# A change to a kernel

A Trainium2 kernel in raw Bass. Each change is traced through the code before it is run; then its result is given, and at the end why.

## The inputs

From the reference program:

~~~python
kernel_name = 'mk_macaron_d1_jaxref_r8_c8e553'
~~~

The reference program's inputs, by name, type and shape:

~~~text
L0_attn_x: float32 [4, 1024, 128]
L0_attn_W_disp: float32 [128, 256]
L0_attn_W_val: float32 [128, 128]
L0_attn_rel_pos_emb: float32 [64, 16]
L0_attn_W_strain: float32 [16, 16]
L0_attn_W_pos: float32 [16, 16]
L0_attn_W_bond: float32 [16, 1]
L0_attn_W_dmg: float32 [16, 16]
L0_attn_b_dmg: float32 [16]
L0_attn_W_dmg_out: float32 [16, 1]
L0_attn_b_dmg_out: float32 [1]
L0_attn_W_cproj: float32 [128, 128]
L0_ffn_rms_w: float32 [128]
L0_ffn_gate_w: float32 [8, 128]
L0_ffn_W1: float32 [8, 128, 512]
L0_ffn_b1: float32 [8, 512]
L0_ffn_W2: float32 [8, 512, 128]
L0_ffn_b2: float32 [8, 128]
~~~

## The kernel

This version passes the check below. Parts that the changes do not touch are left out, as marked.

~~~python
import concourse.bass as bass
from concourse import mybir
from contextlib import ExitStack
def prog(nc, x, W_disp, W_val, rel_pos_emb, W_strain, W_pos, W_bond, W_dmg, b_dmg, W_dmg_out,
         b_dmg_out, W_cproj, rms_w, gate_w, W1, b1, W2, b2, out):
    fp32 = mybir.dt.float32
    i32 = mybir.dt.int32
    u32 = mybir.dt.uint32
    ALU = mybir.AluOpType
    ACT = mybir.ActivationFunctionType
    AX = mybir.AxisListType
    B, T, D = x.shape
    HORIZON, BD = rel_pos_emb.shape
    H = W_disp.shape[1] // BD
    HS = D // H
    P = 128
    TILES = B * T // P
    TB = T // P
    HH = P // BD
    HALVES = H // HH
    BANK = 512
    NB = T // BANK
    OFFS = 16
    GROUPS = HORIZON // OFFS
    PAD = 16
    LTW = GROUPS * T + HORIZON
    BANDW = P + HORIZON
    LN_EPS = 1e-5
    RMS_EPS = 1e-6
    E, _, FF = W1.shape
    FC = FF // P
    SORTED = TILES + E
    UNROLL = 8
    LOOPS = SORTED // UNROLL - 1
    UNITS = 2 * B
    QUADS = 16
    SKEWS = 16
    ctx = ExitStack()
    with ctx:
        def sb(name, shape, dt=fp32):
            return ctx.enter_context(nc.sbuf_tensor(name, shape, dt))
        def pb(name, cols):
            return ctx.enter_context(nc.psum_tensor(name, [P, cols], fp32))
        def sem(name):
            return ctx.enter_context(nc.semaphore(name))
        def window(first, dims):
            return bass.AP(tensor=first.tensor, offset=first.offset, ap=[first.ap[0]] + dims)
        X = sb("X", [P, TILES, D])
        YT = sb("YT", [P, B * T])
        A = [sb(f"A{i}", [P, 4, T]) for i in range(4)]
        DQ, BQ = A[0:2], A[2:4]
        DPAD = [sb(f"DPAD{i}", [P, PAD + T]) for i in range(2)]
        SPAD = sb("SPAD", [P, PAD + T])
        LTF = [sb("LT0", [P, LTW]), sb("LT1", [P, LTW])]
        LT = [lt[:, 0:GROUPS * T].rearrange("p (g t) -> p g t", g=GROUPS) for lt in LTF]
        R = sb("R", [P, 4 * T + 4 * HH * HORIZON + 2 * 2 * HH * BANDW])
        WFF = R
        W1S = R[:, 0:E * FF].rearrange("p (e f) -> p e f", e=E)
        W2AT = E * FF
        W2S = R[:, W2AT:W2AT + E * FF].rearrange("p (e c d) -> p e c d", e=E, c=FC)
        SPAREAT = 2 * E * FF
        SPARE = R[:, SPAREAT:SPAREAT + UNROLL * (D + 1)]
        SPAREN = SPARE.rearrange("p (n d) -> p n d", d=D + 1)
        LTSF = R[:, 0:GROUPS * T]
        LTS = LTSF.rearrange("p (g s) -> p g s", g=GROUPS)
        WT = [R[:, GROUPS * T + i * HH * HORIZON:GROUPS * T + (i + 1) * HH * HORIZON].rearrange(
            "p (h j) -> p h j", h=HH) for i in range(4)]
        BWAT = GROUPS * T + 4 * HH * HORIZON
        BWF = [R[:, BWAT + i * 2 * HH * BANDW:BWAT + (i + 1) * 2 * HH * BANDW].rearrange(
            "p (i c) -> p i c", i=2) for i in range(2)]
        BW = [bw.rearrange("p i (h c) -> p i h c", h=HH) for bw in BWF]
        VGAP = 48
        VF = sb("V", [P, TB * 4 * VGAP])
        V = VF[:, :].rearrange("p (n q c) -> p n q c", n=TB, q=4)
        RD = sb("RD", [P, T])
        SPREAD = RD[:, :].rearrange("p (n j h) -> p n j h", j=OFFS, h=HH)
        M4 = sb("M4", [P, GROUPS, TB, HH])
        M8 = sb("M8", [P, TB, HH])
        UID = LTF[0][:, 0:TILES * (D + 1)].rearrange("p (n d) -> p n d", d=D + 1)
        U = UID[:, :, 0:D]
        YG = LTF[1][:, 0:TILES * D].rearrange("p (n d) -> p n d", d=D)
        B1S = YT
        B2S = RD
        AF = [A[i // 2][:, 2 * (i % 2):2 * (i % 2) + 2, :].rearrange("p i t -> p (i t)") for i in range(8)]
        NSQ = [AF[6][:, 0:T].rearrange("p (n d) -> p n d", d=D),
               AF[7][:, 0:T].rearrange("p (n d) -> p n d", d=D)]
        UT = [AF[2][:, 0:T], AF[3][:, 0:T]]
        GT = [AF[5][:, i * TILES * E:(i + 1) * TILES * E].rearrange("p (n e) -> p n e", e=E)
              for i in range(8)]
        XS = [AF[4][:, i * (D + 1):(i + 1) * (D + 1)] for i in range(UNROLL)]
        XST = [AF[6][:, i * P:(i + 1) * P] for i in range(2)]
        HB = [AF[7][:, i * FF:(i + 1) * FF] for i in range(2)]
        HS_ = [AF[0][:, i * FF:(i + 1) * FF] for i in range(2)]
        HST = [AF[1][:, i * FF:(i + 1) * FF] for i in range(2)]
        YB = [AF[6][:, (2 + i) * D:(3 + i) * D] for i in range(4)]
        STAT = AF[4][:, 1040:1040 + 6 * TILES].rearrange("p (k n) -> p k n", k=6)
        POS = AF[4][:, 1232:1264].bitcast(u32)
        SCORE = AF[4][:, 1264:1296]
        SMALL = AF[4][:, 1296:1344].rearrange("p (k e) -> p k e", k=6)
        CNTI = AF[4][:, 1344:1352].bitcast(i32)
        EIDF = AF[4][:, 1352:1392]
        EID = AF[4][:, 1392:1432].bitcast(i32)
        ONES = AF[4][:, 1536:1536 + P]
        TRI = AF[4][:, 1664:1664 + P]
        COLS = sb("COLS", [P, E + 1])
        GATEW = sb("GATEW", [P, E])
        IT = sb("IT", [P, 4], i32)
        ITF = sb("ITF", [P, 4])
        COL = sb("COL", [P, 128])
        CMASK = sb("CMASK", [P, HORIZON + 48])
        IDENT = sb("IDENT", [P, P])
        SELROW = sb("SELROW", [P, P])
        WSEL = sb("WSEL", [P, 2, 4, 32])
        BDMG = sb("BDMG", [P, 1])
        BOUTH = sb("BOUTH", [P, 1])
        PCOL = sb("PCOL", [P, HORIZON])
        G0 = sb("G0", [P, 2])
        F = sb("F", [P, HALVES, 2, P])
        WVAL = sb("WVAL", [P, D])
        WC = sb("WC", [P, HALVES, D])
        scratch = AF[0].bitcast(i32)
        COLI = scratch[:, 0:128]
        COLSI = scratch[:, 128:256]
        COLBI = scratch[:, 256:384]
        CMI = scratch[:, 384:384 + HORIZON + 48]
        COLH = AF[1][:, 0:128]
        COLB = AF[1][:, 128:256]
        WDISP = AF[7][:, T:T + HALVES * P]
        WDT = AF[7][:, T + 2 * P:T + 4 * P].rearrange("p (h c) -> p h c", h=HALVES)
        BDW = AF[7][:, T + 4 * P:T + 6 * P].rearrange("p (k c) -> p k c", k=2)
        ROWS = AF[6][0:E + 1, T:T + D]
        WREP = AF[6][:, T + 128:T + 160].rearrange("p (k c) -> p k c", k=2)
        REL = AF[6][0:HORIZON, T + 160:T + 176]
        RELT = AF[6][0:BD, T + 176:T + 240]
        WPOS = AF[6][0:BD, T + 240:T + 256]
        WPOSR = AF[6][0:BD, T + 256:T + 384].rearrange("p (h c) -> p h c", h=HH)
        WCOL = AF[6][:, T + 384:T + 386]
        BOUT = AF[6][:, T + 386:T + 387]
        CT = pb("CT", T)
        ACC = [pb("ACC0", T), pb("ACC1", T)]
        SP, SD, SB = CT, ACC[0], ACC[1]
        MX = [pb("MX0", BANK), pb("MX1", BANK)]
        xs_d = nc.dram_tensor("sorted_tokens", (SORTED * P, D + 1), fp32, kind="Internal").ap()
        ys_d = nc.dram_tensor("expert_outputs", (B * T + UNROLL * P, D), fp32, kind="Internal").ap()
        flat_d = nc.dram_tensor("exponentials", (P, LTW), fp32, kind="Internal").ap()
        band_d = nc.dram_tensor("band", (TB, P, HH * BANDW), fp32, kind="Internal").ap()
# ... lines 147 to 178 left out
        y_loaded = [sem(f"y_loaded{i}") for i in range(B)]
        x_arrived = [sem(f"x_arrived{i}") for i in range(UNROLL)]
        y_stored = [sem(f"y_stored{i}") for i in range(4)]
        x_turned = sem("x_turned")
# ... lines 183 to 194 left out
        g0_ready = sem("g0_ready")
        band_cleared = sem("band_cleared")
        bond_proj_done = sem("bond_proj_done")
        damage_proj_done = sem("damage_proj_done")
# ... lines 199 to 204 left out
        d_used = sem("d_used")
        b_used = sem("b_used")
        tanh_done = sem("tanh_done")
        logits_ready = sem("logits_ready")
        max_turned = sem("max_turned")
        max_part = sem("max_part")
        max_final = sem("max_final")
        max_done = sem("max_done")
        max_spread = sem("max_spread")
        shifted = sem("shifted")
        exp_done = sem("exp_done")
        flat_written = sem("flat_written")
        skewed = sem("skewed")
        v_done = sem("v_done")
        v_ready = sem("v_ready")
        den_done = sem("den_done")
        recip_done = sem("recip_done")
        lts_turned = sem("lts_turned")
        wt_ready = sem("wt_ready")
        band_written = [sem(f"band_written{i}") for i in range(4)]
        bw_loaded = [sem(f"bw_loaded{i}") for i in range(2)]
        num_done = sem("num_done")
        o_ready = sem("o_ready")
        cproj_done = sem("cproj_done")
        x_added = sem("x_added")
        out_stored = sem("out_stored")
        def known(u):
            return isinstance(u, int)
        def lag(m):
            return OFFS * (m // 4) + m % 4
        def negated(m):
            return m % 4 == 3
        def columns(m, half):
            return slice(max(lag(m), half * BANK), (half + 1) * BANK)
        def later(sem_name, engine, ph, i, c, back):
            if ph > 0 or not isinstance(i, int) or UNROLL * i + c - back >= 0:
                engine.wait_ge(sem_name, ph * SORTED + UNROLL * i + c - back + 1)
        def slots(engine, slot):
            for i in (0, None, LOOPS):
                held = {}
                if i is None:
                    with engine.Fori(1, LOOPS) as i:
                        for c in range(1, UNROLL + 1):
                            slot(i, c, held)
                else:
                    for c in range(1 if i else -2, UNROLL + 1):
                        slot(i, c, held)
        def inside(i, c):
            return not isinstance(i, int) or 0 <= UNROLL * i + c < SORTED
        def experts_of(engine, i, c, held):
            for t in (c + 1, c - 1):
                if inside(i, t) and t not in held:
                    held[t] = engine.value_load(EID[0:1, bass.ds(UNROLL * i + t, 1)], min_val=0, max_val=E - 1)
            return held.get(c + 1), held.get(c - 1)
        block = ctx.enter_context(nc.Block())
        WL = 16 * (1 + 5 * HH + 4 + 2 * HH)
        @block.sync
        def _(sp):
            for b in range(B):
                sp.dma_start(X[:, b * TB:(b + 1) * TB, :],
                             x[b].rearrange("(n p) d -> p n d", p=P)).then_inc(x_loaded[b], 16)
                if b == 0:
                    sp.dma_start(ROWS[0:E, :], gate_w).then_inc(rows_loaded, 16)
                    sp.dma_start(ROWS[E:E + 1, :], rms_w.unsqueeze(0)).then_inc(rows_loaded, 16)
            sp.wait_ge(spare_ready, 1)
            def clear_sorted():
                sp.dma_start(xs_d.rearrange("(g p n) d -> p g (n d)", p=P, n=UNROLL),
                             SPARE.unsqueeze(1).broadcast_to([P, SORTED // UNROLL, UNROLL * (D + 1)])
                             ).then_inc(xs_cleared, 16)
            def load_experts():
                sp.dma_start(W1S, W1.rearrange("e d f -> d e f")).then_inc(ffn_loaded, 16)
                for e in range(E):
                    sp.dma_start(W2S[:, e, :, :], W2[e].rearrange("(c f) d -> f c d", c=FC)
                                 ).then_inc(ffn_loaded, 16)
                sp.dma_start(B1S[:, :], b1.rearrange("e f -> (e f)").partition_broadcast(P)
                             ).then_inc(ffn_loaded, 16)
                sp.dma_start(B2S[:, :], b2.rearrange("e d -> (e d)").partition_broadcast(P)
                             ).then_inc(ffn_loaded, 16)
            clear_sorted()
            load_experts()
            sp.dma_start(WDISP, W_disp).then_inc(w_loaded, 16)
            for h in range(HH):
                rows = slice(h * BD, (h + 1) * BD)
                sp.dma_start(WREP[rows, 0, :], W_strain).then_inc(w_loaded, 16)
                sp.dma_start(WREP[rows, 1, :], W_dmg).then_inc(w_loaded, 16)
                sp.dma_start(WCOL[rows, 0:1], W_bond).then_inc(w_loaded, 16)
                sp.dma_start(WCOL[rows, 1:2], W_dmg_out).then_inc(w_loaded, 16)
                sp.dma_start(BDMG[rows, :], b_dmg.unsqueeze(1)).then_inc(w_loaded, 16)
            sp.dma_start(REL, rel_pos_emb).then_inc(w_loaded, 16)
            sp.dma_start(WPOS, W_pos).then_inc(w_loaded, 16)
# ... lines 295 to 297 left out
            for hh in range(HALVES):
                for h in range(HH):
                    row = 32 * (h % 4) + 16 * (h // 4)
                    first = (hh * HH + h) * HS
                    sp.dma_start(WC[row:row + HS, hh, :], W_cproj[first:first + HS, :]).then_inc(w_loaded, 16)
            def sorted_tiles(ph):
                sp.wait_ge(scattered, 16 * TILES * (ph + 1))
                for c in range(UNROLL):
                    sp.dma_start(XS[c], xs_d[c * P:(c + 1) * P, :]).then_inc(x_arrived[c], 16)
                with sp.Fori(0, LOOPS) as i:
                    for c in range(UNROLL):
                        sp.wait_ge(y_stored[c % 4], 16 * ((SORTED // 4) * ph + 2 * i + c // 4 + 1))
                        sp.dma_start(XS[c], xs_d[bass.ds((UNROLL * i + UNROLL + c) * P, P), :]
                                     ).then_inc(x_arrived[c], 16)
                for k in range(4):
                    sp.wait_ge(y_stored[k], 16 * (SORTED // 4) * (ph + 1))
                for b in range(B):
                    sp.dma_start(YG[:, b * TB:(b + 1) * TB, :],
                                 ys_d[b * T:(b + 1) * T, :].rearrange("(n p) d -> p n d", p=P)
                                 ).then_inc(y_loaded[b], 16)
            sorted_tiles(0)
            clear_sorted()
            sp.dma_start(band_d.rearrange("n s c -> s n c"),
                         VF[:, :].unsqueeze(1).broadcast_to([P, TB, HH * BANDW])).then_inc(band_cleared, 16)
            def bands(v, hh):
                sp.wait_ge(exp_done, v + 1)
                if not (known(v) and v == 0):
                    sp.wait_ge(lts_turned, TB * v)
                sp.dma_start(flat_d, LTF[hh][:, :]).then_inc(flat_written, 16)
                sp.wait_ge(flat_written, 16 * (v + 1))
                skew = bass.AP(tensor=flat_d.tensor, offset=0,
                               ap=[[HH * LTW + 1, OFFS], [LTW, HH], [T + OFFS, GROUPS], [1, T]])
                sp.dma_start(LTS, skew).then_inc(skewed, 16)
                for op in ("w0", "w1", "w2", "w3", "r0", "w4", "w5", "r1", "w6", "w7", "r2", "r3"):
                    n = int(op[1])
                    if op[0] == "w":
                        sp.wait_ge(wt_ready, TB * v + n + 1)
                        to = bass.AP(tensor=band_d.tensor, offset=n * P * HH * BANDW,
                                     ap=[[HH * BANDW + 1, P], [BANDW, HH], [1, HORIZON]])
                        sp.dma_start(to, WT[n % 4]).then_inc(band_written[n % 4], 16)
                    else:
                        for blk in (2 * n, 2 * n + 1):
                            sp.wait_ge(band_written[blk % 4], 16 * (2 * v + blk // 4 + 1))
                        if not (known(v) and v == 0 and n < 2):
                            sp.wait_ge(num_done, 4 * v + n - 1)
                        if known(v) and v == 0 and n == 0:
                            sp.wait_ge(xs_cleared, 32)
                        sp.dma_start(BWF[n % 2], band_d[2 * n:2 * n + 2].rearrange("i s c -> s i c")
                                     ).then_inc(bw_loaded[n % 2], 16)
            def store(b):
                sp.wait_ge(ffn_added, B + b + 1)
                sp.dma_start(out[b].rearrange("(n p) d -> p n d", p=P),
                             X[:, b * TB:(b + 1) * TB, :]).then_inc(out_stored, 16)
            for v in range(UNITS):
                bands(v, v % 2)
            sp.wait_ge(num_done, 4 * UNITS)
            sp.wait_ge(x_added, 2 * UNITS)
            load_experts()
            sorted_tiles(1)
            for b in range(B):
                store(b)
            sp.wait_ge(out_stored, 16 * B)
        @block.gpsimd
        def _(pool):
# ... lines 362 to 365 left out
            pool.iota(COLBI, [[1, 8], [0, 16]], base=0, channel_multiplier=0).then_inc(pool_const, 1)
            pool.iota(CMI, [[1, HORIZON + 48]], base=-48, channel_multiplier=0).then_inc(pool_const, 1)
            pool.wait_ge(spare_cleared, 1)
            pool.iota(SPAREN[:, :, D:D + 1].bitcast(i32), [[P, UNROLL]], base=B * T, channel_multiplier=1
                      ).then_inc(spare_ready, 1)
            def scatter(ph):
                pool.wait_ge(norm_ready, 2 * B * ph + 1)
                pool.iota(UID[:, :, D:D + 1].bitcast(i32), [[P, TILES]], base=0, channel_multiplier=1
                          ).then_inc(numbered, 1)
                pool.wait_ge(numbered, ph + 1)
                pool.wait_ge(route_ready, ph + 1)
                pool.wait_ge(xs_cleared, 16 * (ph + 1))
                for n in range(TILES):
                    pool.indirect_dma_start(
                        out=xs_d, out_offset=bass.IndirectOffsetOnAxis(POS[:, n:n + 1], 0),
                        in_=UID[:, n, :], in_offset=None).then_inc(scattered, 16)
            def outputs(ph):
                for t in range(SORTED):
                    pool.wait_ge(y_ready, SORTED * ph + t + 1)
                    pool.indirect_dma_start(
                        out=ys_d, out_offset=bass.IndirectOffsetOnAxis(XS[t % UNROLL][:, D:D + 1].bitcast(u32), 0),
                        in_=YB[t % 4], in_offset=None).then_inc(y_stored[t % 4], 16)
            scatter(0)
            outputs(0)
            def difference(u, hh, m):
                if m == 0:
                    pool.wait_ge(dpad_ready, 2 * u + 2)
                if not (known(u) and u == 0 and m < 2):
                    pool.wait_ge(d_used, QUADS * u + m - 1)
                lo = lag(m)
                n = 3 if m == 0 else 4
                past = window(DPAD[hh][:, PAD - 12:PAD - 11], [[4, n], [1, T - lo]])
                now = window(DPAD[hh][:, PAD + lo:PAD + lo + 1], [[0, n], [1, T - lo]])
                one, other = (now, past) if negated(m) else (past, now)
                pool.tensor_tensor(DQ[m % 2][:, 0:n, lo:T], one, other, ALU.subtract).then_inc(diff_d, 1)
            for u in (0, 1):
# ... lines 402 to 410 left out
        def _(act):
            def squares(r, b):
                act.wait_ge(norm_centred, B * r + b + 1)
                act.activation(NSQ[b % 2], U[:, b * TB:(b + 1) * TB, :], ACT.Square).then_inc(norm_squares, 1)
            def roots(r, b):
                act.wait_ge(norm_args, B * r + b + 1)
                cols = slice(b * TB, (b + 1) * TB)
                act.activation(STAT[:, 5, cols], STAT[:, 2, cols], ACT.Sqrt).then_inc(norm_roots, 1)
            def norm(r, after):
                for b in range(B + 2):
                    if b < B:
                        squares(r, b)
                    if 1 <= b <= B:
                        roots(r, b - 1)
                    if b >= 2:
                        after(b - 2)
            def evacuate(ph, b):
                act.wait_ge(u_transposed, 2 * B * ph + b + 1)
                if b >= 2:
                    act.wait_ge(gate_logits, B * ph + b - 1)
                act.activation(UT[b % 2], ACC[b % 2][:, :], ACT.Copy).then_inc(u_evacuated, 1)
# ... lines 432 to 434 left out
                def slot(i, c, held):
                    if inside(i, c + 1):
                        later(biased, act, ph, i, c + 1, 0)
                        later(h_turned, act, ph, i, c + 1, 2)
                        act.activation(HS_[(c + 1) % 2], HB[(c + 1) % 2], ACT.Silu).then_inc(silu_done, 1)
                    if inside(i, c):
                        later(h_turned, act, ph, i, c, 0)
                        later(down_done, act, ph, i, c, 2)
                        act.activation(HST[c % 2], ACC[0][:, (c % 2) * BANK:(c % 2 + 1) * BANK], ACT.Copy
                                       ).then_inc(ht_ready, 1)
# ... lines 445 to 448 left out
            def tokens(b):
                act.wait_ge(u_transposed, B + b + 1)
                act.activation(YT[:, b * T:(b + 1) * T], ACC[b % 2][:, :], ACT.Copy).then_inc(yt_ready, 1)
            norm(1, tokens)
            act.wait_ge(weights_ready, 6)
            act.activation(G0[:, 0:1], BDMG[:, :], ACT.Gelu).then_inc(g0_ready, 1)
            act.activation(G0[:, 1:2], PCOL[:, HORIZON - 1:HORIZON], ACT.Gelu).then_inc(g0_ready, 1)
            def gelu_damage(u, m):
                act.wait_ge(diff_d, QUADS * u + m + 1)
                quad = DQ[m % 2][:, 0:3 if m == 0 else 4, lag(m):T]
                act.activation(quad, quad, ACT.Gelu, bias=BDMG[:, :], scale=-1.0 if negated(m) else 1.0
                               ).then_inc(gelu_d, 1)
            def gelu_bond(u, m):
                act.wait_ge(diff_b, QUADS * u + m + 1)
                quad = BQ[m % 2][:, 0:3 if m == 0 else 4, lag(m):T]
                act.activation(quad, quad, ACT.Gelu).then_inc(gelu_b, 1)
            def damage(u, hh, jg):
                act.wait_ge(d_used, QUADS * u + 4 * jg + 4)
                if jg == 0 and not (known(u) and u < 2):
                    act.wait_ge(skewed, SKEWS * (u - 1))
                    act.wait_ge(den_done, 2 * (u - 1))
                act.activation(LT[hh][:, jg, :], SD[:, :], ACT.Tanh, bias=BOUTH[:, :], scale=0.5
                               ).then_inc(tanh_done, 1)
            def exponentials(v, hh):
                act.wait_ge(shifted, 2 * v + 2)
                act.activation(LT[hh][:, :, :], LT[hh][:, :, :], ACT.Exp).then_inc(exp_done, 1)
            def unit(u, hh, v):
                for m in range(QUADS):
                    gelu_damage(u, m)
                    gelu_bond(u, m)
                    if m % 4 == 3:
                        damage(u, hh, m // 4)
                    if m == 2 and v is not None:
                        exponentials(v, 1 - hh)
# ... lines 483 to 500 left out
        def _(dve):
            dve.memset(WC[:, :, :], 0.0).then_inc(dve_const, 1)
            dve.memset(VF[:, :], 0.0).then_inc(dve_const, 1)
            dve.memset(LTF[0][:, TILES * (D + 1):LTW], 0.0).then_inc(dve_const, 1)
            dve.memset(LTF[1][:, GROUPS * T:LTW], 0.0).then_inc(dve_const, 1)
            done = [4]
            def step(ins):
                ins.then_inc(dve_const, 1)
                done[0] += 1
                dve.wait_ge(dve_const, done[0])
# ... lines 511 to 520 left out
            def attention_constants():
# ... lines 522 to 544 left out
                for kind in range(2):
                    step(dve.tensor_tensor(BDW[:, kind, :].rearrange("p (h c) -> p h c", c=BD),
                                           COLB.rearrange("p (h c) -> p h c", c=BD),
                                           WREP[:, kind, :].unsqueeze(1).broadcast_to([P, HH, BD]), ALU.mult))
                dve.tensor_copy(WPOSR, WPOS.unsqueeze(1).broadcast_to([BD, HH, BD])).then_inc(consts_ready, 1)
                dve.wait_ge(pe_const, 2)
                dve.tensor_copy(RELT, MX[0][0:BD, 0:HORIZON]).then_inc(weights_ready, 1)
                dve.wait_ge(pe_const, 3)
                dve.tensor_copy(WDT.rearrange("p h c -> p (h c)"), MX[1][:, 0:HALVES * P]).then_inc(weights_ready, 1)
                dve.wait_ge(pe_const, 4)
                dve.tensor_copy(PCOL[:, :], MX[0][:, 0:HORIZON]).then_inc(weights_ready, 1)
                dve.wait_ge(pe_const, 5)
                dve.tensor_copy(F[:, :, :, :].rearrange("p h k c -> p (h k c)"), MX[1][:, :]).then_inc(weights_ready, 1)
            def wide(row, b):
                return STAT[:, row, b * TB:(b + 1) * TB].unsqueeze(2).broadcast_to([P, TB, D])
            def norm(r, rms, arrive):
                for b in range(B + 1):
                    if b < B:
                        arrive(b)
                        norm_centre(r, b)
                    if b > 0:
                        norm_scale(r, b - 1, rms)
            def norm_centre(r, b):
                tiles = slice(b * TB, (b + 1) * TB)
                n = B * r + b + 1
                dve.tensor_reduce(STAT[:, 0, tiles], X[:, tiles, :], AX.X, ALU.add).then_inc(norm_sums, 1)
                dve.wait_ge(norm_sums, n)
                dve.tensor_scalar(STAT[:, 1, tiles], STAT[:, 0, tiles], 1.0 / D, None, ALU.mult
                                  ).then_inc(norm_means, 1)
                dve.wait_ge(norm_means, n)
                dve.tensor_tensor(U[:, tiles, :], X[:, tiles, :], wide(1, b), ALU.subtract
                                  ).then_inc(norm_centred, 1)
# ... lines 577 to 600 left out
            def rstep(ins):
                ins.then_inc(route_steps, 1)
                routed[0] += 1
                dve.wait_ge(route_steps, routed[0])
            def spread(table):
                return table.unsqueeze(2).broadcast_to([P, TILES, E])
# ... lines 607 to 686 left out
            def add_outputs(ph, b):
                dve.wait_ge(y_loaded[b], 16 * (ph + 1))
                for n in range(b * TB, (b + 1) * TB):
                    last = dve.scalar_tensor_tensor(X[:, n, :], YG[:, n, :], SCORE[:, n:n + 1], X[:, n, :],
                                                    ALU.mult, ALU.add)
                last.then_inc(ffn_added, 1)
                dve.wait_ge(ffn_added, B * ph + b + 1)
            def copy_damage(u, hh, half):
                dve.wait_ge(damage_proj_done, 2 * u + half + 1)
                if not (known(u) and u < 2):
                    dve.wait_ge(diff_d, QUADS * (u - 1))
                at = PAD + half * BANK
                bank = MX[half] if known(u) and u == 0 else MX[1]
                dve.tensor_copy(DPAD[hh][:, at:at + BANK], bank[:, :]).then_inc(dpad_ready, 1)
            def copy_bond(u):
                dve.wait_ge(bond_proj_done, u + 1)
                dve.tensor_copy(SPAD[:, PAD:PAD + T], SP[:, :]).then_inc(spad_ready, 1)
                dve.wait_ge(spad_ready, u + 1)
            def difference(u, m):
                if not (known(u) and u == 0 and m < 2):
                    dve.wait_ge(b_used, QUADS * u + m - 1)
                lo = lag(m)
                for i in range(3 if m == 0 else 4):
                    back = 4 * (3 - i)
                    j = lo + back
                    last = dve.scalar_tensor_tensor(
                        BQ[m % 2][:, i, lo:T], SPAD[:, PAD - back:PAD - back + T - lo],
                        PCOL[:, HORIZON - 1 - j:HORIZON - j], SP[:, lo:T], ALU.add, ALU.subtract)
                last.then_inc(diff_b, 1)
            def logits(u, hh, jg):
                dve.wait_ge(tanh_done, 4 * u + jg + 1)
                dve.wait_ge(b_used, QUADS * u + 4 * jg + 4)
                dve.scalar_tensor_tensor(LT[hh][:, jg, :], LT[hh][:, jg, :], -5.0, SB[:, :], ALU.mult, ALU.add
                                         ).then_inc(logits_ready, 1)
            def maxima(u, jg, half):
                dve.wait_ge(max_turned, 8 * u + 2 * jg + half + 1)
                bank = MX[0] if jg == 2 else MX[half]
                dve.tensor_reduce(M4[:, jg, half * 4:half * 4 + 4, :],
                                  bank[:, :].rearrange("p (n j h) -> p n h j", n=4, h=HH), AX.X, ALU.max
                                  ).then_inc(max_part, 1)
            def out_rows(v, half):
                dve.wait_ge(num_done, 4 * v + 2 * half + 2)
                dve.wait_ge(recip_done, 2 * v + half + 1)
                cols = slice(half * BANK, (half + 1) * BANK)
                dve.tensor_tensor(RD[:, cols], MX[half][:, :], RD[:, cols], ALU.mult).then_inc(o_ready, 1)
            def add_x(v, vb, half):
                dve.wait_ge(cproj_done, 2 * v + half + 1)
                first = vb * TB + half * TB // 2
                xs = X[:, first:first + TB // 2, :]
                dve.tensor_tensor(xs, xs, MX[half][:, :].rearrange("p (n d) -> p n d", d=D), ALU.add
                                  ).then_inc(x_added, 1)
            def task(m, hh, v, vb, u=None, nxt=False):
                if v is not None:
                    if m == 0:
# ... lines 741 to 746 left out
                        dve.wait_ge(max_final, v + 1)
                        dve.tensor_reduce(SPREAD, M8[:, :, :].unsqueeze(2).unsqueeze(4).broadcast_to(
                            [P, TB, OFFS, HH, 1]), AX.X, ALU.max).then_inc(max_done, 1)
                    if m == 1:
                        lt = LT[1 - hh]
                        for half in range(2):
                            dve.wait_ge(max_spread, 2 * v + half + 1)
                            cols = slice(half * BANK, (half + 1) * BANK)
                            dve.tensor_tensor(lt[:, :, cols], lt[:, :, cols],
                                              window(MX[half][:, 0:1], [[0, GROUPS], [1, BANK]]), ALU.subtract
                                              ).then_inc(shifted, 1)
                    if m == 2:
                        dve.wait_ge(v_done, v + 1)
                        if known(v) and v == 0:
                            dve.wait_ge(band_cleared, 16)
                        vals = MX[0][:, :].rearrange("p (n r q e) -> p n r q e", n=TB, r=2, q=4)
                        for r in range(2):
                            last = dve.tensor_copy(V[:, :, :, 32 * r:32 * r + HS], vals[:, :, r, :, :])
                        last.then_inc(v_ready, 1)
                if m in (2, 3) and nxt:
                    copy_damage(u + 1, 1 - hh, m - 2)
                if v is not None:
                    if m in (3, 4):
                        half = m - 3
                        dve.wait_ge(den_done, 2 * v + half + 1)
                        dve.reciprocal(RD[:, half * BANK:(half + 1) * BANK], MX[half][:, :]).then_inc(recip_done, 1)
                    if 6 <= m <= 9:
                        for blk in (2 * (m - 6), 2 * (m - 6) + 1):
                            dve.wait_ge(lts_turned, TB * v + blk + 1)
                            if not (known(v) and v == 0 and blk < 4):
                                dve.wait_ge(band_written[blk % 4], 16 * (2 * v + blk // 4))
                            dve.tensor_copy(WT[blk % 4], MX[blk % 2][:, :].rearrange("p (j h) -> p h j", h=HH)
                                            ).then_inc(wt_ready, 1)
                    if m == 11:
                        out_rows(v, 0)
                    if m == 12:
                        add_x(v, vb, 0)
                if u is not None:
                    if m in (5, 10):
                        for half in range(2):
                            maxima(u, m // 10, half)
                    if m in (13, 14):
                        maxima(u, 2, m - 13)
                if v is not None:
                    if m == 14:
                        out_rows(v, 1)
                    if m == 15:
                        add_x(v, vb, 1)
            def unit(u, hh, v, vb, v2, vb2, nxt):
                copy_bond(u)
                difference(u, 0)
                if v2 is not None:
                    task(15, 1 - hh, v2, vb2)
                for m in range(1, QUADS):
                    if m % 4 == 1 and m > 1:
                        logits(u, hh, m // 4 - 1)
                    if m == 1 and v is not None:
                        logits(v, 1 - hh, 3)
                    difference(u, m)
                    task(m - 1, hh, v, vb, u, nxt)
            norm(0, True, lambda b: dve.wait_ge(x_loaded[b], 16))
            route(0)
            attention_constants()
            experts(0)
            norm(1, False, lambda b: add_outputs(0, b))
            for half in range(2):
                copy_damage(0, 0, half)
            for u in range(UNITS):
                v = u - 1 if u > 0 else None
                v2 = u - 2 if u > 1 else None
                unit(u, u % 2, v, (u - 1) // 2, v2, (u - 2) // 2, u < UNITS - 1)
            task(15, 1, UNITS - 2, B - 1)
            logits(UNITS - 1, 1, 3)
            for m in range(QUADS):
                task(m, 0, UNITS - 1, B - 1)
                if m == 1:
                    for b in range(B):
# ... lines 824 to 827 left out
                        if b > 0:
                            norm_scale(2, b - 1, True)
            dve.wait_ge(x_added, 2 * UNITS)
            norm_centre(2, B - 1)
            norm_scale(2, B - 1, True)
            route(1)
            experts(1)
            for b in range(B):
                add_outputs(1, b)
        @block.tensor
        def _(pe):
            pe.wait_ge(consts_ffn, 1)
# ... lines 840 to 842 left out
            def attention_constants():
                pe.wait_ge(consts_ready, 1)
                pe.wait_ge(w_loaded, WL)
                pe.transpose(MX[0][0:BD, 0:HORIZON], REL[:, :], IDENT[0:HORIZON, 0:HORIZON]).then_inc(pe_const, 1)
                for hh in range(HALVES):
                    last = pe.transpose(MX[1][:, hh * P:(hh + 1) * P], WDISP[:, hh * P:(hh + 1) * P], IDENT[:, :])
                last.then_inc(pe_const, 1)
                pe.wait_ge(weights_ready, 4)
                pe.matmul(MX[0][:, 0:HORIZON], WPOSR[:, :, :].rearrange("p h c -> p (h c)"), RELT[:, :],
                          start=True, stop=True).then_inc(pe_const, 1)
                for hh in range(HALVES):
                    for kind in range(2):
# ... lines 855 to 859 left out
            def turn(r, b):
                pe.wait_ge(norm_ready, B * r + b + 1)
                for n in range(TB):
                    last = pe.transpose(ACC[b % 2][:, n * P:(n + 1) * P], U[:, b * TB + n, :], IDENT[:, :])
                last.then_inc(u_transposed, 1)
            def gate(ph, b):
                if b >= 2:
                    pe.wait_ge(u_evacuated, B * ph + b - 1)
                turn(2 * ph, b)
                pe.wait_ge(u_evacuated, B * ph + b + 1)
                for n in range(TB):
                    at = (b * TB + n) * E
                    last = pe.matmul(CT[:, at:at + E], UT[b % 2][:, n * P:(n + 1) * P], GATEW[:, :],
                                     start=True, stop=True)
                last.then_inc(gate_logits, 1)
            def ffn(ph):
# ... lines 876 to 884 left out
                def slot(i, c, held):
                    e_up, e_down = experts_of(pe, i, c, held)
                    if inside(i, c + 2):
                        k = (c + 2) % 2
                        pe.wait_ge(x_arrived[(c + 2) % UNROLL],
                                   16 * ((SORTED // UNROLL) * ph + i + (c + 2) // UNROLL + 1))
                        later(xt_ready, pe, ph, i, c + 2, 2)
                        pe.transpose(MX[k][:, 0:P], XS[(c + 2) % UNROLL][:, 0:D], IDENT[:, :]).then_inc(x_turned, 1)
                    if inside(i, c + 1):
                        k = (c + 1) % 2
                        later(xt_ready, pe, ph, i, c + 1, 0)
                        later(biased, pe, ph, i, c + 1, 2)
                        pe.matmul(CT[:, k * BANK:(k + 1) * BANK], XST[k], WFF[:, bass.ds(e_up * FF, FF)],
                                  start=True, stop=True).then_inc(up_done, 1)
                    if inside(i, c):
                        k = c % 2
# ... lines 901 to 924 left out
            def damage_half(u, b, hh, half):
                bank = MX[half] if known(u) and u == 0 else MX[1]
                pe.matmul(bank[:, :], F[:, hh, 0, :], YT[:, b * T + half * BANK:b * T + (half + 1) * BANK],
                          start=True, stop=True).then_inc(damage_proj_done, 1)
            def bond(u, b, hh):
                if not (known(u) and u == 0):
                    pe.wait_ge(diff_b, QUADS * u)
                for half in range(NB):
                    last = pe.matmul(SP[:, half * BANK:(half + 1) * BANK], F[:, hh, 1, :],
                                     YT[:, b * T + half * BANK:b * T + (half + 1) * BANK], start=True, stop=True)
                last.then_inc(bond_proj_done, 1)
            def reduce(m, kind, quad, sums):
                k = m % 4
                for half in range(NB):
                    cols = columns(m, half)
                    for q in range(4):
                        if m == 0 and q == 0:
                            src = G0[:, 1 - kind:2 - kind].broadcast_to([P, BANK])
                        else:
                            src = quad[:, 3 - q, cols]
                        last = pe.matmul(sums[32 * q:32 * q + 32, cols], WSEL[:, kind, k, :], src,
                                         start=(k == 0), stop=(k == 3), tile_position=(0, 32 * q),
                                         skip_group_check=True)
                return last
            def reduce_damage(u, m):
                if m % 4 == 0 and not (known(u) and u == 0 and m == 0):
                    pe.wait_ge(tanh_done, 4 * u + m // 4)
                pe.wait_ge(gelu_d, QUADS * u + m + 1)
                reduce(m, 1, DQ[m % 2], SD).then_inc(d_used, 1)
            def reduce_bond(u, m):
                if m % 4 == 0 and not (known(u) and u == 0 and m == 0):
                    pe.wait_ge(logits_ready, 4 * u + m // 4)
                pe.wait_ge(gelu_b, QUADS * u + m + 1)
                if m % 4 == 3:
                    at = 48 - OFFS * (m // 4)
                    pe.matmul(SB[:, 0:HORIZON], IDENT[:, :], CMASK[:, at:at + HORIZON],
                              start=False, stop=False, skip_group_check=True)
                reduce(m, 0, BQ[m % 2], SB).then_inc(b_used, 1)
            def turn_logits(u, hh, jg, half):
                if half == 0:
                    pe.wait_ge(logits_ready, 4 * u + jg + 1)
                bank = MX[0] if jg == 2 else MX[half]
                for i in range(4):
                    tok = (4 * half + i) * P
                    last = pe.transpose(bank[:, i * P:(i + 1) * P], LT[hh][:, jg, tok:tok + P], IDENT[:, :])
                last.then_inc(max_turned, 1)
            def spread_max(v):
                pe.wait_ge(max_done, v + 1)
                for half in range(2):
                    for i in range(4):
                        last = pe.matmul(MX[half][:, i * P:(i + 1) * P],
                                         SPREAD[:, 4 * half + i, :, :].rearrange("p j h -> p (j h)"),
                                         IDENT[:, :], start=True, stop=True)
                    last.then_inc(max_spread, 1)
            def values(v, vb, hh):
                for blk in range(TB):
                    last = pe.matmul(MX[0][:, blk * 64:blk * 64 + 64], YT[:, vb * T + blk * P:vb * T + (blk + 1) * P],
                                     WVAL[:, hh * 64:hh * 64 + 64], start=True, stop=True)
                last.then_inc(v_done, 1)
            def denominators(v, hh, half):
                for g in range(GROUPS):
                    last = pe.matmul(MX[half][:, :], SELROW[:, :], LT[hh][:, g, half * BANK:(half + 1) * BANK],
                                     start=(g == 0), stop=(g == GROUPS - 1))
                last.then_inc(den_done, 1)
            def turn_skewed(v, blk):
                for g in range(GROUPS):
                    last = pe.transpose(MX[blk % 2][:, g * P:(g + 1) * P], LTS[:, g, blk * P:(blk + 1) * P],
                                        IDENT[:, :])
                last.then_inc(lts_turned, 1)
            def numerators(v, c):
                pe.wait_ge(bw_loaded[c % 2], 16 * (2 * v + c // 2 + 1))
                for i in range(2):
                    blk = 2 * c + i
                    half, at = blk // 4, (blk % 4) * P
                    width = BANDW if blk % 4 < 3 else P
                    for r in range(2):
                        for q in range(4):
                            rows = slice(32 * q, 32 * q + 32)
                            gap = V[:, blk, q, 16 * r:16 * r + 32]
                            last = pe.matmul(MX[half][rows, at:at + width], gap, BW[c % 2][:, i, 4 * r + q, 0:width],
                                             start=(blk == 0 and r == 0), stop=(blk % 4 == 3 and r == 1),
                                             tile_position=(0, 32 * q), skip_group_check=True)
                    if blk == 3:
                        for r in range(2):
                            for q in range(4):
                                rows = slice(32 * q, 32 * q + 32)
                                gap = V[:, blk, q, 16 * r:16 * r + 32]
                                last = pe.matmul(MX[1][rows, 0:HORIZON], gap,
                                                 BW[c % 2][:, i, 4 * r + q, P:BANDW],
                                                 start=(r == 0), stop=False,
                                                 tile_position=(0, 32 * q), skip_group_check=True)
                last.then_inc(num_done, 1)
            def cproj(v, hh, half):
                pe.wait_ge(o_ready, 2 * v + half + 1)
                for i in range(4):
                    tok = (4 * half + i) * P
                    last = pe.matmul(MX[half][:, i * P:(i + 1) * P], RD[:, tok:tok + P], WC[:, hh, :],
                                     start=True, stop=True)
                last.then_inc(cproj_done, 1)
            def piece(m, hh, v, vb, u=None, nxt=None):
                some = v is not None
                lead = u is not None
                if m == 0 and some:
                    if not (known(v) and v == 0):
                        pe.wait_ge(x_added, 2 * v)
                    pe.wait_ge(max_part, 8 * v + 6)
                    for half in range(2):
                        turn_logits(v, 1 - hh, 3, half)
                if m == 1 and some:
                    spread_max(v)
                if m == 2:
                    if some:
# ... lines 1037 to 1052 left out
                if m == 5 and lead:
                    if some:
                        pe.wait_ge(recip_done, 2 * v + 2)
                    else:
                        pe.wait_ge(dpad_ready, 2 * u + 4)
                    for half in range(2):
                        turn_logits(u, hh, 0, half)
                if 6 <= m <= 9 and some:
                    if m == 6:
                        pe.wait_ge(skewed, SKEWS * (v + 1))
                    for blk in (2 * (m - 6), 2 * (m - 6) + 1):
                        if blk >= 2:
                            pe.wait_ge(wt_ready, TB * v + blk - 1)
                        elif lead:
                            pe.wait_ge(max_part, 8 * u + blk + 1)
                        else:
                            pe.wait_ge(recip_done, 2 * v + blk + 1)
                        turn_skewed(v, blk)
                if m == 10 and lead:
                    if some:
                        pe.wait_ge(wt_ready, TB * v + TB)
                    else:
                        pe.wait_ge(max_part, 8 * u + 2)
                    for half in range(2):
                        turn_logits(u, hh, 1, half)
                if m == 11 and some:
                    if lead:
                        pe.wait_ge(max_part, 8 * u + 4)
                    else:
                        pe.wait_ge(wt_ready, TB * v + TB)
                    numerators(v, 0)
# ... lines 1084 to 1103 left out
            def unit(u, hh, v, vb, nxt):
                for m in range(QUADS):
                    if m == QUADS - 1 and nxt is not None:
                        bond(u + 1, nxt, 1 - hh)
                    reduce_damage(u, m)
                    piece(m, hh, v, vb, u, nxt)
                    reduce_bond(u, m)
# ... lines 1111 to 1117 left out
            GATES = {4: 0, 6: 1, 8: 2}
# ... lines 1119 to 1124 left out
_INS = ['L0_attn_x', 'L0_attn_W_disp', 'L0_attn_W_val', 'L0_attn_rel_pos_emb', 'L0_attn_W_strain', 'L0_attn_W_pos', 'L0_attn_W_bond', 'L0_attn_W_dmg', 'L0_attn_b_dmg', 'L0_attn_W_dmg_out', 'L0_attn_b_dmg_out', 'L0_attn_W_cproj', 'L0_ffn_rms_w', 'L0_ffn_gate_w', 'L0_ffn_W1', 'L0_ffn_b1', 'L0_ffn_W2', 'L0_ffn_b2']
_OUTS = [((4, 1024, 128), 'float32')]
def kernel(**inputs):
# ... lines 1128 to 1133 left out
    for name in _INS:
        a = _np.ascontiguousarray(inputs[name])
        arrays[f"in_{name}_dram"] = a
        args.append(nc.dram_tensor(f"in_{name}_dram", a.shape, _mybir.dt.from_np(a.dtype), kind="ExternalInput").ap())
    for i, (shape, dtype) in enumerate(_OUTS):
        dt = _mybir.dt.from_np(_np.dtype(dtype))
        args.append(nc.dram_tensor(f"out_{i}_dram", shape, dt, kind="ExternalOutput").ap())
# ... lines 1141 to 1145 left out
~~~

## The check

Each version is built for the chip and then run in the instruction-level simulator with its race detector on. The run must end, and the outputs must be finite and agree with the reference within bounds. A version can fail by a data race, a semaphore race, a deadlock, NaN or inf, wrong values, a read of memory that it has not written, or a refusal by the build. The simulator fills memory that was never written with NaN and refuses most reads of bytes that still belong to an earlier tile. The race detector takes semaphore waits and drains, with what follows from them, as order. Queue order serves between TensorE's matmuls and transposes, except in the row-tile case below; on another engine it does not order a compute instruction's write after an earlier compute instruction's read, whatever the distance. It also counts as data races, when nothing orders them, two engines on one PSUM bank and 32-partition quadrant, reads included; two matmuls from different row tiles of one tiling mode into one bank and quadrant; and two Pool instructions in which different Q7 cores both read or both write the same 16 partitions, the cores being counted from each operand's start partition. A wait on an engine's compute instruction covers its earlier compute instructions. Most reads of SBUF or PSUM bytes last written under another tensor's name are refused, padding included.

## Change 1, to the kernel above

~~~diff
--- before.py
+++ after.py
@@ -24,7 +24,8 @@
     GROUPS = HORIZON // OFFS
     PAD = 16
     LTW = GROUPS * T + HORIZON
-    BANDW = P + HORIZON
+    KEYS = 64
+    BANDW = KEYS + HORIZON
     LN_EPS = 1e-5
     RMS_EPS = 1e-6
     E, _, FF = W1.shape
@@ -54,6 +55,7 @@
         LTF = [sb("LT0", [P, LTW]), sb("LT1", [P, LTW])]
         LT = [lt[:, 0:GROUPS * T].rearrange("p (g t) -> p g t", g=GROUPS) for lt in LTF]
         R = sb("R", [P, 4 * T + 4 * HH * HORIZON + 2 * 2 * HH * BANDW])
+        assert R.shape[1] >= 2 * E * FF + UNROLL * (D + 1)
         WFF = R
         W1S = R[:, 0:E * FF].rearrange("p (e f) -> p e f", e=E)
         W2AT = E * FF
@@ -71,6 +73,7 @@
         BW = [bw.rearrange("p i (h c) -> p i h c", h=HH) for bw in BWF]
         VGAP = 48
         VF = sb("V", [P, TB * 4 * VGAP])
+        assert VF.shape[1] >= HH * BANDW
         V = VF[:, :].rearrange("p (n q c) -> p n q c", n=TB, q=4)
         RD = sb("RD", [P, T])
         SPREAD = RD[:, :].rearrange("p (n j h) -> p n j h", j=OFFS, h=HH)
@@ -223,6 +226,7 @@
         wt_ready = sem("wt_ready")
         band_written = [sem(f"band_written{i}") for i in range(4)]
         bw_loaded = [sem(f"bw_loaded{i}") for i in range(2)]
+        strips_done = sem("strips_done")
         num_done = sem("num_done")
         o_ready = sem("o_ready")
         cproj_done = sem("cproj_done")
@@ -318,7 +322,8 @@
             sorted_tiles(0)
             clear_sorted()
             sp.dma_start(band_d.rearrange("n s c -> s n c"),
-                         VF[:, :].unsqueeze(1).broadcast_to([P, TB, HH * BANDW])).then_inc(band_cleared, 16)
+                         VF[:, 0:HH * BANDW].unsqueeze(1).broadcast_to([P, TB, HH * BANDW])
+                         ).then_inc(band_cleared, 16)
             def bands(v, hh):
                 sp.wait_ge(exp_done, v + 1)
                 if not (known(v) and v == 0):
@@ -332,12 +337,14 @@
                     n = int(op[1])
                     if op[0] == "w":
                         sp.wait_ge(wt_ready, TB * v + n + 1)
-                        to = bass.AP(tensor=band_d.tensor, offset=n * P * HH * BANDW,
-                                     ap=[[HH * BANDW + 1, P], [BANDW, HH], [1, HORIZON]])
-                        sp.dma_start(to, WT[n % 4]).then_inc(band_written[n % 4], 16)
+                        for z in range(P // KEYS):
+                            to = bass.AP(tensor=band_d.tensor, offset=(n * P + z * KEYS) * HH * BANDW,
+                                         ap=[[HH * BANDW + 1, KEYS], [BANDW, HH], [1, HORIZON]])
+                            sp.dma_start(to, WT[n % 4][z * KEYS:(z + 1) * KEYS, :, :]
+                                         ).then_inc(band_written[n % 4], 16)
                     else:
                         for blk in (2 * n, 2 * n + 1):
-                            sp.wait_ge(band_written[blk % 4], 16 * (2 * v + blk // 4 + 1))
+                            sp.wait_ge(band_written[blk % 4], 32 * (2 * v + blk // 4 + 1))
                         if not (known(v) and v == 0 and n < 2):
                             sp.wait_ge(num_done, 4 * v + n - 1)
                         if known(v) and v == 0 and n == 0:
@@ -774,7 +781,7 @@
                         for blk in (2 * (m - 6), 2 * (m - 6) + 1):
                             dve.wait_ge(lts_turned, TB * v + blk + 1)
                             if not (known(v) and v == 0 and blk < 4):
-                                dve.wait_ge(band_written[blk % 4], 16 * (2 * v + blk // 4))
+                                dve.wait_ge(band_written[blk % 4], 32 * (2 * v + blk // 4))
                             dve.tensor_copy(WT[blk % 4], MX[blk % 2][:, :].rearrange("p (j h) -> p h j", h=HH)
                                             ).then_inc(wt_ready, 1)
                     if m == 11:
@@ -993,26 +1000,30 @@
                 last.then_inc(lts_turned, 1)
             def numerators(v, c):
                 pe.wait_ge(bw_loaded[c % 2], 16 * (2 * v + c // 2 + 1))
-                for i in range(2):
+                def strip(i, z, r, q, bank, at, first, width, start):
                     blk = 2 * c + i
-                    half, at = blk // 4, (blk % 4) * P
-                    width = BANDW if blk % 4 < 3 else P
-                    for r in range(2):
-                        for q in range(4):
-                            rows = slice(32 * q, 32 * q + 32)
-                            gap = V[:, blk, q, 16 * r:16 * r + 32]
-                            last = pe.matmul(MX[half][rows, at:at + width], gap, BW[c % 2][:, i, 4 * r + q, 0:width],
-                                             start=(blk == 0 and r == 0), stop=(blk % 4 == 3 and r == 1),
-                                             tile_position=(0, 32 * q), skip_group_check=True)
-                    if blk == 3:
+                    keys = slice(z * KEYS, (z + 1) * KEYS)
+                    return pe.matmul(MX[bank][32 * q:32 * q + 32, at:at + width],
+                                     V[keys, blk, q, 16 * r:16 * r + 32],
+                                     BW[c % 2][keys, i, 4 * r + q, first:first + width],
+                                     start=start, stop=False, tile_position=(z * KEYS, 32 * q),
+                                     skip_group_check=True)
+                for n, z in enumerate((0, 1) if c % 2 == 0 else (1, 0)):
+                    if n:
+                        pe.wait_ge(strips_done, 4 * v + c + 1)
+                    for i in range(2):
+                        blk = 2 * c + i
+                        half, at = blk // 4, (blk % 4) * P
+                        width = BANDW if blk % 4 < 3 or z == 0 else KEYS
                         for r in range(2):
                             for q in range(4):
-                                rows = slice(32 * q, 32 * q + 32)
-                                gap = V[:, blk, q, 16 * r:16 * r + 32]
-                                last = pe.matmul(MX[1][rows, 0:HORIZON], gap,
-                                                 BW[c % 2][:, i, 4 * r + q, P:BANDW],
-                                                 start=(r == 0), stop=False,
-                                                 tile_position=(0, 32 * q), skip_group_check=True)
+                                last = strip(i, z, r, q, half, at + z * KEYS, 0, width, blk == 0 and z == 0 and r == 0)
+                        if blk == 3 and z == 1:
+                            for r in range(2):
+                                for q in range(4):
+                                    last = strip(i, 1, r, q, 1, 0, KEYS, HORIZON, r == 0)
+                    if n == 0:
+                        last.then_inc(strips_done, 1)
                 last.then_inc(num_done, 1)
             def cproj(v, hh, half):
                 pe.wait_ge(o_ready, 2 * v + half + 1)
~~~

### Trace

1. The diff, hunk by hunk.
   - `KEYS = 64`; `BANDW` goes from 192 to 128. This resizes `R`, `BWF`, `BW` and `band_d`.
   - One assert on `R`, one on `VF`.
   - New semaphore `strips_done`.
   - The clear of `band_d` reads `VF[:, 0:HH * BANDW]`.
   - Each band write becomes two DMAs of 64 keys; the SP waits on `band_written` go from 16 to 32 per block.
   - The DVE wait on `band_written` before `WT` is rewritten also goes to 32.
   - `numerators` is rebuilt as 64-row strips at `tile_position=(z * KEYS, 32 * q)`, into `MX[0]` and `MX[1]`, with a wait between strips and `stop=False`.

2. Sizes. The output shape gives B=4, T=1024, D=128; TB=8, TILES=32. With HH=8 and 64 value columns per half, HS=8 and HORIZON=64. The `EID` width gives SORTED=40 and E=8; `B1S = YT` gives FF=512. `R` is 4096+2048+4096 = 10240 columns; the assert needs 8192+1032 = 9224 and holds. `VF` has 1536 columns and needs 1024. Space shrinks.

3. Aliases inside `R`. `BWAT` is 6144, so `BWF[0]` is 6144..8192 and `BWF[1]` is 8192..10240. `SPARE`, 8192..9224, formerly lay mostly under `BWF[0]`, and now lies wholly under `BWF[1]`. Could the first load of `BWF[1]` land while the second `clear_sorted` still reads `SPARE`? The line `sp.wait_ge(xs_cleared, 32)` stands before r0, and r1 is issued later by the same SP program, so both clears have landed. `W2S` is 4096..8192, under `WT` and `BWF[0]`. Phase 0 weights lay under both before the change, and the start of `BWF[0]` has not moved. The second `load_experts` waits for `num_done` of 32, so all `BW` reads have ended. Closed.

4. The clear of `band_d`. The source is 1024 zero columns of `VF`, and the destination is [128, 8, 1024]; shapes match. `VF` is first overwritten by the copy into `V`, after `dve.wait_ge(band_cleared, 16)`. The band writes wait on `wt_ready`, which DVE gives after that wait. The clear is ordered before them.

5. Addresses of the band writes. Block n, strip z starts at row n*128+64z with steps 1025, 128, 1. Key k of the strip places offset j at column k+j, at most 126 of 128. The last element is 63*1025+7*128+63 = 65534, below the strip's 65536, so the strips are disjoint. The last block ends inside 8*131072. `WT[n % 4][64:128]` is a legal DMA source. Positions repeat in every unit, so the zeros outside them survive.

6. Counts on `band_written`. Each block adds 32, and each semaphore serves two blocks per unit. r0 at v=0 waits for 32 on semaphores 0 and 1; w4 and w5 follow it in SP order. r1 waits for 32 on semaphores 2 and 3 before w6 and w7. r2 and r3 wait for 64, before w0 of the next unit. Could a later DMA's partial increments fill an earlier wait? The Trainium skill's DMA page warns of this when transfers share a semaphore. Here the next pair is issued only after the full previous total was seen, and a wait of 32 needs both DMAs whole. DVE for block 4 waits for 32*(2v+1); w4 cannot be issued until DVE has copied that block, so no other increment can meet it. At v=3, block 0 it waits for 192 = three units of 64. No cycle appears: w0 needs only `wt_ready` of block 0.

7. Writes of `band_d` against earlier reads. w0 of the next unit follows r2 and r3 on SP, but these DMAs are not ordered by queue. `bw_loaded` is waited by `numerators`, whose `num_done` leads through `out_rows`, and later DVE work writes the next `WT`. Both strip DMAs sit behind the same `wt_ready` wait. Covered.

8. The algebra of the strips. For key 64z+k of block blk, column c stands for query blk*128+64z+c. The target is `at + z*KEYS`, which matches. Ordinary strips take 128 columns. Block 3, z=0 fills 384..512 of `MX[0]`; z=1 takes 64 columns to 448..512, and its columns 64..128 go to `MX[1]` 0..64. Block 7, z=1 is cut at 64 columns, past which no query exists. No strip crosses a bank.

9. Accumulation bits. `start` is true for block 0, z=0, r=0 in each quadrant, the first matmul of c=0 there. It clears the whole bank's bits for that quadrant. Then c=0 writes 0..256 with z=0, then 64..320 with z=1. For c=1, z=1 comes first: 320..448, 448..512. Columns 320 upward have clear bits and are overwritten by r=0, then added to by r=1. z=0 then adds onto 256..512, all set. `MX[1]` is opened by the block 3 spill at r=0, before c=2 adds to 0..64 and overwrites beyond. c=3 completes it. Values agree and all 512 columns are written.

10. Row tiles. z=0 and z=1 are different row tiles writing one bank and quadrant, which queue order does not cover. In c=0 the order is 0, wait, 1; in c=1 it is 1, wait, 0; c=2 and c=3 repeat this. Every change of z inside a call is closed by `pe.wait_ge(strips_done, 4 * v + c + 1)`; the increment sits on the last matmul of the first pass. Across calls, c=0 ends at z=1 and c=1 begins at z=1; c=1 ends at 0 and c=2 begins at 0; c=2 ends at 1, c=3 begins at 1. The count is one per call, so c=1 of v=0 waits for 2 and c=3 of v=7 waits for 32. The spill into `MX[1]`, made at z=1 of c=1, precedes that call's wait; c=2 starts z=0 after it. Closed.

11. Neighbours on the banks. `out_rows` waits for `num_done` 4v+2 or 4v+4, and those counts fall at the end of c=1 and c=3. `cproj` waits for `o_ready`. The bank use per c is unchanged: c=0 only `MX[0]`, c=1 both, c=2 and c=3 only `MX[1]`. The remaining `piece` lines are left out; the diff does not alter them.

12. Operands. `V[keys, ...]` is [64, 32] and `BW[c % 2][keys, ...]` is [64, width]; both start at partition 0 or 64, which matches the row position, and the output starts at 32q. The Trainium skill's TensorE page asks for that match at 0/32/64/96. With `stop=False` throughout, the PSUM page says `last_mm` has no observable effect; the calls carry `skip_group_check=True`. How an unclosed group is tracked is not printed, and no failure follows from it.

13. Weighing. No fault was followed to a failure. The riskiest access is the second strip's matmul into the same bank and quadrant from the other row tile; the `strips_done` wait, together with the alternating z order across calls, closes it. The forecast is a pass, with a small remainder for the unclosed group flag and the left-out lines.

Verdict before the run: it passes the check (chance of passing: 87 in 100).

### Result

The version passed the check. It also gave the right result on a Trainium2 chip.

## Why change 1 passed

A near version failed with a data race:

~~~text
PsumBankConflict: PSUM bank conflict (core 0): PE WRITE(MX0) and the earlier PE WRITE(MX0) both use PSUM bank 6, partitions 0-31, and nothing orders them: the earlier instruction is PE instruction #1068 and engine PE is only synchronized with PE instructions through #1051. PSUM collision: two Tensor Engine matmuls from different row tiles (stationary operands at SBUF partitions 0 and 64, tiling mode 64x32) write the same PSUM bank quadrant (partitions 0-31 and 0-31) without ordering. The PE array runs different row tiles of one tiling mode concurrently; on trn2 this is NRT error 1004 (PSUM_COLLISION) at 4 or more fp32 columns per matmul and silently wrong sums at 1-2 columns.
[cut]
~~~

From that version to this one:

~~~diff
--- before.py
+++ after.py
@@ -227,4 +227,5 @@
         band_written = [sem(f"band_written{i}") for i in range(4)]
         bw_loaded = [sem(f"bw_loaded{i}") for i in range(2)]
+        strips_done = sem("strips_done")
         num_done = sem("num_done")
         o_ready = sem("o_ready")
@@ -1008,16 +1009,20 @@
                                      start=start, stop=False, tile_position=(z * KEYS, 32 * q),
                                      skip_group_check=True)
-                for i in range(2):
-                    blk = 2 * c + i
-                    half, at = blk // 4, (blk % 4) * P
-                    for r in range(2):
-                        for z in range(P // KEYS):
-                            width = BANDW if blk % 4 < 3 or z == 0 else KEYS
-                            for q in range(4):
-                                last = strip(i, z, r, q, half, at + z * KEYS, 0, width, blk == 0 and r == 0 and z == 0)
-                    if blk == 3:
+                for n, z in enumerate((0, 1) if c % 2 == 0 else (1, 0)):
+                    if n:
+                        pe.wait_ge(strips_done, 4 * v + c + 1)
+                    for i in range(2):
+                        blk = 2 * c + i
+                        half, at = blk // 4, (blk % 4) * P
+                        width = BANDW if blk % 4 < 3 or z == 0 else KEYS
                         for r in range(2):
                             for q in range(4):
-                                last = strip(i, 1, r, q, 1, 0, KEYS, HORIZON, r == 0)
+                                last = strip(i, z, r, q, half, at + z * KEYS, 0, width, blk == 0 and z == 0 and r == 0)
+                        if blk == 3 and z == 1:
+                            for r in range(2):
+                                for q in range(4):
+                                    last = strip(i, 1, r, q, 1, 0, KEYS, HORIZON, r == 0)
+                    if n == 0:
+                        last.then_inc(strips_done, 1)
                 last.then_inc(num_done, 1)
             def cproj(v, hh, half):
~~~

The riskiest place is `strip`: `keys`, which starts at partition `z * KEYS`, puts z=0 and z=1 in different row tiles, and both write bank `MX[bank]`, rows `32 * q` to `32 * q + 32`. The check's text and the PSUM page state the deciding rule: TensorE queue order does not protect two row tiles of one tiling mode writing one bank and quadrant.

The near version ran `for z in range(P // KEYS)` inside `r` with no wait. Its message names MX0, bank 6, partitions 0-31, stationary operands at partitions 0 and 64, mode 64x32. The likely pair is a z=0 and a z=1 strip at q=0; the message does not name the block.

Here z is the outer loop. It changes once per call, behind `pe.wait_ge(strips_done, 4 * v + c + 1)`, which the first pass meets with `last.then_inc(strips_done, 1)`. The order `(0, 1) if c % 2 == 0 else (1, 0)` makes each call begin in the row tile where the previous one ended, across units too, so queue order is enough there.

Accumulation survives the reversal: in c=1 the z=1 strips open columns 320 to 512 of `MX[0]` on clear bits, and z=0 then adds over 256 to 512. The message puts the chip's penalty at error 1004 for 4 or more columns; strips here have at least 64.

The trace in hindsight. Step 10 decided it: it took the row-tile rule, found the only change of z inside each call behind the `strips_done` wait, and followed the alternating order across calls. Its counts hold: 2 for c=1 of v=0, 32 for c=3 of v=7. Step 9's columns and step 5's last element, 65534, recount correctly.

The result bears on step 12's doubt: the version passed the check with its strips left at `stop=False` and `skip_group_check=True`, and the chip's values were right. Step 11 rested partly on left-out `piece` lines, saying only that the diff leaves them unaltered.

To carry over. When a matmul's contraction is split into row tiles of one tiling mode that write one PSUM bank and quadrant, check every change of row tile, inside a call and across calls, for a completion wait or a drain, and recheck which strip first writes each column after the bits are cleared.
